# A change to a kernel

A Trainium2 kernel in raw Bass. Each change is traced through the code before it is run; then its result is given, and at the end why.

## The inputs

The reference program's inputs, by name, type and shape:

~~~text
x: float32 [64, 64, 1024]
cond_128: float32 [64, 128]
fside_S_0: float32 [64]
L0_cond_weight: float32 [64, 16, 9]
L0_cond_c_weight: float32 [64, 128]
L0_ffn_kernel: float32 [1024, 1024]
L0_ffn_bias: float32 [1024]
~~~

## The kernel

This version passes the check below.

~~~python
from contextlib import ExitStack
import concourse.bass as bass
from concourse import mybir
ALU = mybir.AluOpType
ACT = mybir.ActivationFunctionType
F32 = mybir.dt.float32
F32R = mybir.dt.float32r
BF16 = mybir.dt.bfloat16
I16 = mybir.dt.int16
AX_X = mybir.AxisListType.X
P = 128
N, C, L = 64, 64, 1024
GROUPS, TAPS, C_DIM = 4, 9, 128
CG = C // GROUPS
Q = P // CG
BLOCKS = L // Q
WIN = BLOCKS + 1
PAD = TAPS // 2
NS = P // CG
TILES = N // NS * GROUPS
F = 1024
HALF = 512
NH = HALF // BLOCKS
JH = HALF // P
TINY = 2.0 ** -126
LAG, LATE, CATCH_UP = 2, 5, (10, 15, 20)
XWIN, XSPLIT, LEVELS, YRING, ORING, RSRING = 4, 3, 6, 6, 6, 8
KB = F // P
K_INT = 4
ACT_K = (0, 1, 4, 5, 6, 7)
DVE_K = (2, 3)
WHOLE = 28
WARM = 2
LAST = TILES - 1
def build(nc, xw, xr, wt, cond_t, cw_t, cond_bias, ker, bias, out):
    with ExitStack() as ctx:
        def sb(name, shape, dt):
            return ctx.enter_context(nc.sbuf_tensor(name, shape, dt))
        def ps(name, shape, dt=F32):
            return ctx.enter_context(nc.psum_tensor(name, shape, dt))
        def sem(name):
            return ctx.enter_context(nc.semaphore(name))
        ident = sb("ident", [P, P], F32)
        ident_b = sb("ident_b", [P, P], BF16)
        ones = sb("ones", [P, P], F32)
        mask = sb("mask", [P, NS], F32)
        mask_q = sb("mask_q", [P, NS], F32)
        same = sb("same", [P, CG], F32)
        same_b = sb("same_b", [P, Q, CG], F32)
        warm = sb("warm", [P, 2], F32)
        select = sb("select", [P, N], F32R)
        w_raw = sb("w_raw", [P, 2, Q, GROUPS, CG], F32)
        w_hi = sb("w_hi", [P, 2, GROUPS, Q, CG], F32R)
        w_lo = sb("w_lo", [P, 2, GROUPS, Q, CG], F32R)
        condt = sb("condt", [C_DIM, N], F32)
        cond2 = sb("cond2", [C_DIM, 2, N], F32)
        cwt = sb("cwt", [C_DIM, C], F32)
        cbias = sb("cbias", [1, C], F32)
        ctx_r = sb("ctx_r", [P, C], F32R)
        ctx2 = sb("ctx2", [P, GROUPS, Q, CG], F32R)
        k_raw = sb("k_raw", [P, KB, Q * P], F32)
        k_max = sb("k_max", [P, KB], F32)
        k_scale = sb("k_scale", [P, KB], F32)
        k_inv = sb("k_inv", [P, KB], F32)
        k_int = sb("k_int", [P, K_INT, Q * P], I16)
        k_scale_b = sb("k_scale_b", [P, F], F32)
        kq = sb("kq", [P, Q, F], BF16)
        b_row = sb("b_row", [P, F], F32)
        b_stat = sb("b_stat", [P, 4], F32)
        b_int = sb("b_int", [P, F], I16)
        bq = sb("bq", [P, F], F32)
        xwin = sb("xwin", [P, XWIN, NS * WIN], F32)
        x_hi = sb("x_hi", [P, XSPLIT, NS, WIN], F32R)
        x_lo = sb("x_lo", [P, XSPLIT, NS, WIN], F32R)
        col_max = sb("col_max", [P, 2, NS, Q], F32)
        inv8 = sb("inv8", [P, 2, NS], F32)
        picked = sb("picked", [P, 2, NS], F32)
        row_scale = sb("row_scale", [P, RSRING], F32)
        a_int = sb("a_int", [P, 2, NS * BLOCKS], I16)
        a_t = sb("a_t", [P, LEVELS, Q, NS, CG], BF16)
        y = sb("y", [P, YRING, F], F32)
        y_max = sb("y_max", [P, 2], F32)
        last_max = sb("last_max", [P, 2], F32)
        y_scale = sb("y_scale", [P, 2], F32)
        y_inv = sb("y_inv", [P, 2], F32)
        y_int = sb("y_int", [P, 2, F], I16)
        o_sb = sb("o_sb", [P, ORING, F], F32)
        conv_ps = ps("conv_ps", [P, 2, 2, HALF])
        dense_ps = ps("dense_ps", [P, 2, HALF])
        small_ps = ps("small_ps", [P, HALF])
        spread_ps = small_ps[:, 0:NS * Q]
        cmax_ps = small_ps[:, NS * Q:NS * Q + NS]
        rmax_ps = small_ps[:, NS * Q + NS:NS * Q + 2 * NS]
        turn_ps = ps("turn_ps", [P, NS, P], I16)
        turn_f32 = turn_ps[:].rearrange("b j p -> b (j p)").bitcast(F32)
        s = {name: sem(name) for name in (
            "cond_in", "b_in", "ones_made", "ident_made", "ident_b_made", "warm_made",
            "mask_made", "mask_q_made", "same_made", "same_b_made", "select_made", "cond_made", "ctx_mm",
            "ctx_rounded", "ctx_made", "w_hi_made", "w_lo_made",
            "k_max_made", "k_scale_made", "k_inv_made", "k_rounded_dve", "k_rounded_act",
            "k_turned", "k_taken", "b_max_made", "b_scale_made", "b_inv_made",
            "b_rounded", "b_made",
            "hi_made", "lo_made", "conv_made", "col_max_made", "col_max_masked",
            "max_spread", "row_max_made", "picked_made", "inv_made", "a_rounded", "a_rounded_dve", "a_turned",
            "a_made", "dense_made0", "dense_made1", "scaled0", "scaled1", "biased0", "biased1", "biased_last", "biased0_pool",
            "y_max_made", "y_scale_made", "y_inv_made", "y_rounded", "y_dequantised", "o_made", "last_max", "last_rounded", "last_made")}
        w_in = [sem(f"w_in{i}") for i in range(2)]
        xwin_in = [sem(f"xwin_in{i}") for i in range(XWIN)]
        k_in = [sem(f"k_in{i}") for i in range(KB // 2)]
        x_in = [sem(f"x_in{i}") for i in range(ORING)]
        stored = [sem(f"stored{i}") for i in range(ORING)]
        def conv_cols(at):
            return conv_ps[:, at].rearrange("p h (n b) -> p (h n) b", b=BLOCKS)
        block = ctx.enter_context(nc.Block())
        def wait(eng, name, value):
            if value > 0:
                eng.wait_ge(s[name] if isinstance(name, str) else name, value)
        def there(t):
            return 0 <= t < TILES
        def half(h):
            return slice(h * HALF, (h + 1) * HALF)
        def second_step(t):
            return t + LATE - sum(t >= t0 for t0 in CATCH_UP)
        def seconds(k):
            return [t for t in range(TILES) if second_step(t) == k]
        def outs(k):
            return [t for t in seconds(k - 2) if t < LAST]
        def pool_adds(t, h):
            return t < LAST and (h == 1 or t > LAST - 3)
        def dense_bank(t, h):
            return conv_ps[:, (LAST + 1) % 2, h, :] if t == LAST - 1 else dense_ps[:, h, :]
        def nth(t, ring):
            return 16 * (t // ring + 1)
        def k_bank(user):
            if user == 2:
                return turn_f32
            return dense_ps[:, 0 if user in (0, 3) else 1, :]
        K_USERS = (0, 1, "scale0", 2, 3, 4, 5, 6, 7, "scale1")
        def k_taken_of(what):
            return K_USERS.index(what) + 1 if what in K_USERS else 0
        @block.sync
        def _(sp):
            def load_k(pair):
                sp.dma_start(k_raw[:, 2 * pair:2 * pair + 2, :],
                             ker[2 * pair:2 * pair + 2].rearrange("f p d -> p f d")
                             ).then_inc(k_in[pair], 16)
            def load_xwin(t):
                wait(sp, "lo_made", t - XWIN + 1)
                sp.dma_start(xwin[:, t % XWIN, :], xw[t]).then_inc(xwin_in[t % XWIN], 16)
            for ch in range(2):
                sp.dma_start(w_raw[:, ch].rearrange("p q g o -> p (q g o)"), wt[ch]
                             ).then_inc(w_in[ch], 16)
            load_xwin(0)
            load_k(0)
            load_k(1)
            load_xwin(1)
            load_xwin(2)
            sp.dma_start(b_row[:], bias.partition_broadcast(P)).then_inc(s["b_in"], 16)
            load_xwin(3)
            load_k(2)
            load_k(3)
            def load_x(t):
                at = t % ORING
                if t >= ORING:
                    sp.wait_ge(stored[at], nth(t - ORING, ORING))
                sp.dma_start(o_sb[:, at, :], xr[t]).then_inc(x_in[at], 16)
            def store(t):
                sp.wait_ge(s["o_made"], t + 1)
                sp.dma_start(out[t], o_sb[:, t % ORING, :]).then_inc(stored[t % ORING], 16)
            def store_last():
                for h in range(2):
                    sp.wait_ge(s["last_made"], h + 1)
                    sp.dma_start(out[LAST][:, half(h)], o_sb[:, LAST % ORING, half(h)]
                                 ).then_inc(stored[LAST % ORING], 16)
            for k in range(1, second_step(LAST) + 3):
                if XWIN <= k + XWIN - 1 < TILES:
                    load_xwin(k + XWIN - 1)
                if there(k - 3):
                    load_x(k - 3)
                for t in outs(k - 1):
                    store(t)
            store_last()
            for at in range(ORING):
                sp.wait_ge(stored[at], nth(LAST - (LAST - at) % ORING, ORING)
                           + 16 * (at == LAST % ORING))
        @block.gpsimd
        def _(pool):
            pool.memset(ones[:], 1.0).then_inc(s["ones_made"], 1)
            pool.wait_ge(s["ones_made"], 1)
            pool.affine_select(out=ident[:], in_=ones[:], compare_op=ALU.is_equal, fill=0.0,
                               base=0, pattern=[[-1, P]], channel_multiplier=1
                               ).then_inc(s["ident_made"], 1)
            def split_w(ch):
                pool.wait_ge(s["w_hi_made"], ch + 1)
                pool.tensor_tensor(w_lo[:, ch], w_raw[:, ch].rearrange("p q g o -> p g q o"),
                                   w_hi[:, ch].bitcast(F32), ALU.subtract
                                   ).then_inc(s["w_lo_made"], 1)
            def split(t):
                wait(pool, "hi_made", t + 1)
                wait(pool, "k_rounded_dve", 2 if t == 1 else 0)
                wait(pool, "conv_made", t - XSPLIT + 1)
                at = t % XSPLIT
                pool.tensor_tensor(x_lo[:, at].rearrange("p n b -> p (n b)"),
                                   xwin[:, t % XWIN, :],
                                   x_hi[:, at].bitcast(F32).rearrange("p n b -> p (n b)"),
                                   ALU.subtract).then_inc(s["lo_made"], 1)
            def add_bias(t, h):
                wait(pool, f"scaled{h}", t + 1)
                wait(pool, "b_made", 1)
                pool.tensor_tensor(y[:, t % YRING, half(h)], y[:, t % YRING, half(h)],
                                   bq[:, half(h)], ALU.add
                                   ).then_inc(s["biased1" if h else "biased0_pool"], 1)
            def add_x(t):
                at = t % ORING
                wait(pool, "y_dequantised", t + 1)
                pool.wait_ge(x_in[at], nth(t, ORING))
                pool.tensor_tensor(o_sb[:, at, :], y[:, t % YRING, :], o_sb[:, at, :], ALU.add
                                   ).then_inc(s["o_made"], 1)
            for ch in range(2):
                split_w(ch)
            for t in range(2):
                split(t)
            for k in range(second_step(LAST) + 2):
                for t in seconds(k - 1):
                    for h in range(2):
                        if pool_adds(t, h):
                            add_bias(t, h)
                if there(k + 2):
                    split(k + 2)
                for t in outs(k):
                    add_x(t)
        @block.scalar
        def _(act):
            act.dma_start(condt[:], cond_t).then_inc(s["cond_in"], 16)
            act.dma_start(cwt[:], cw_t).then_inc(s["cond_in"], 16)
            act.dma_start(cbias[:], cond_bias.unsqueeze(0)).then_inc(s["cond_in"], 16)
            act.wait_ge(s["ones_made"], 1)
            act.activation(warm[:], ones[:, 0:2], ACT.Copy, scale=ones[:, 2:3]
                           ).then_inc(s["warm_made"], 1)
            act.wait_ge(s["ident_made"], 1)
            act.copy(ident_b[:], ident[:]).then_inc(s["ident_b_made"], 1)
            for part in range(2):
                rows = slice(part * N, (part + 1) * N)
                act.copy(select[rows, :], ident[rows, rows]).then_inc(s["select_made"], 1)
            act.wait_ge(s["cond_in"], 48)
            act.copy(cond2[:], condt[:].unsqueeze(1).to_broadcast([C_DIM, 2, N])
                     ).then_inc(s["cond_made"], 1)
            for ch in range(2):
                act.wait_ge(w_in[ch], 16)
                act.copy(w_hi[:, ch], w_raw[:, ch].rearrange("p q g o -> p g q o")
                         ).then_inc(s["w_hi_made"], 1)
            def round_x(t):
                wait(act, xwin_in[t % XWIN], nth(t, XWIN))
                wait(act, "conv_made", t - XSPLIT + 1)
                wait(act, "lo_made", t - XSPLIT + 1)
                act.copy(x_hi[:, t % XSPLIT].rearrange("p n b -> p (n b)"),
                         xwin[:, t % XWIN, :]).then_inc(s["hi_made"], 1)
            def k_round(fb):
                act.wait_ge(s["k_inv_made"], fb // 2 + 1)
                act.activation(k_int[:, fb % K_INT], k_raw[:, fb, :], ACT.Copy,
                               scale=k_inv[:, fb:fb + 1]).then_inc(s["k_rounded_act"], 1)
            def k_take(user):
                act.wait_ge(s["k_turned"], user + 1)
                what = K_USERS[user]
                if what in ("scale0", "scale1"):
                    ins = act.copy(k_scale_b[:, half(int(what[-1]))], k_bank(user))
                else:
                    ins = act.copy(kq[:, :, what * P:(what + 1) * P],
                                   k_bank(user).bitcast(I16).rearrange("b (q f) -> b q f", q=Q))
                ins.then_inc(s["k_taken"], 1)
            def bias_levels():
                act.wait_ge(s["b_inv_made"], 1)
                act.activation(b_int[:], b_row[:], ACT.Copy, scale=b_stat[:, 2:3]
                               ).then_inc(s["b_rounded"], 1)
                act.wait_ge(s["b_rounded"], 1)
                act.activation(bq[:], b_int[:], ACT.Copy, scale=b_stat[:, 1:2]
                               ).then_inc(s["b_made"], 1)
            def take_levels(t):
                wait(act, "a_turned", t + 1)
                wait(act, "dense_made0", t - LEVELS + 1)
                wait(act, "dense_made1", t - LEVELS + 1)
                act.copy(a_t[:, t % LEVELS].rearrange("b q j o -> b j q o"),
                         turn_ps[:].rearrange("b j (q o) -> b j q o", q=Q)
                         ).then_inc(s["a_made"], 1)
            def round_levels(t):
                at = t % 2
                if t < WHOLE:
                    return
                wait(act, "inv_made", t + 1)
                wait(act, "a_turned", t - 1)
                for n in range(NS // 2, NS):
                    ins = act.activation(a_int[:, at, n * BLOCKS:(n + 1) * BLOCKS],
                                         conv_cols(at)[:, n, :], ACT.Copy,
                                         scale=inv8[:, at, n:n + 1])
                ins.then_inc(s["a_rounded"], 1)
            def quantise(t):
                wait(act, "y_inv_made", t + 1)
                wait(act, "y_dequantised", t - 1)
                act.activation(y_int[:, t % 2], y[:, t % YRING, :], ACT.Copy,
                               scale=y_inv[:, t % 2:t % 2 + 1]).then_inc(s["y_rounded"], 1)
                wait(act, "y_rounded", t + 1)
                act.activation(y[:, t % YRING, :], y_int[:, t % 2], ACT.Copy,
                               scale=y_scale[:, t % 2:t % 2 + 1]).then_inc(s["y_dequantised"], 1)
            def quantise_last():
                at = LAST % 2
                wait(act, "y_inv_made", LAST + 1)
                wait(act, "y_dequantised", LAST - 1)
                for h in range(2):
                    act.activation(y_int[:, at, half(h)], y[:, LAST % YRING, half(h)], ACT.Copy,
                                   scale=y_inv[:, at:at + 1]).then_inc(s["last_rounded"], 1)
            round_x(0)
            k_round(0)
            k_round(1)
            round_x(1)
            for user in range(5):
                k_take(user)
            round_x(2)
            take_levels(0)
            round_x(3)
            take_levels(1)
            round_x(4)
            bias_levels()
            take_levels(2)
            round_x(5)
            k_round(4)
            k_round(5)
            k_take(5)
            take_levels(3)
            k_take(6)
            round_x(6)
            k_round(6)
            k_round(7)
            k_take(7)
            take_levels(4)
            k_take(8)
            k_take(9)
            round_x(7)
            for k in range(6, second_step(LAST) + 2):
                if there(k - 1):
                    take_levels(k - 1)
                if there(k + 2):
                    round_x(k + 2)
                for t in outs(k)[:1]:
                    quantise(t)
                if there(k):
                    round_levels(k)
                for t in outs(k)[1:]:
                    quantise(t)
            quantise_last()
        @block.tensor
        def _(pe):
            def warm_up():
                for i in range(WARM):
                    pe.matmul(turn_f32.rearrange("p (i f) -> p i f", f=P), ident[:],
                              ident[:].unsqueeze(1).to_broadcast([P, JH, P]),
                              start=True, stop=True)
            pe.wait_ge(s["ident_made"], 1)
            warm_up()
            pe.wait_ge(s["cond_made"], 1)
            pe.matmul(small_ps[:, 0:C], cond2[:].rearrange("d p n -> d (p n)"), cwt[:],
                      start=True, stop=False)
            pe.matmul(small_ps[:, 0:C], ones[0:1, :], cbias[:], start=False, stop=True
                      ).then_inc(s["ctx_mm"], 1)
            warm_up()
            def terms(t, pairs):
                at, g, x_at = t % 2, t % GROUPS, t % XSPLIT
                for x, w in pairs:
                    if x is x_lo:
                        wait(pe, "lo_made", t + 1)
                    if t == 0 and w is w_lo:
                        pe.wait_ge(s["w_lo_made"], 2)
                    for ch in range(2):
                        for hs in range(2):
                            mm = pe.matmul(
                                conv_ps[:, at, hs, :].rearrange("p (n b) -> p n b", n=NH),
                                w[:, ch, g].rearrange("p q o -> p (q o)"),
                                x[:, x_at, hs * NH:(hs + 1) * NH, ch:ch + BLOCKS],
                                start=False, stop=False, skip_group_check=True)
                return mm
            def conv_start(t):
                at, g, n0 = t % 2, t % GROUPS, t // GROUPS * NS
                wait(pe, "a_rounded_dve", t - 1)
                wait(pe, "a_rounded", t - 1 - WHOLE)
                wait(pe, "hi_made", t + 1)
                for hs in range(2):
                    ns = slice(n0 + hs * NH, n0 + (hs + 1) * NH)
                    pe.matmul(
                        conv_ps[:, at, hs, :].rearrange("p (n b) -> p n b", n=NH),
                        ctx2[:, g].rearrange("k q o -> k (q o)"),
                        select[:, ns].unsqueeze(2).to_broadcast([P, NH, BLOCKS]),
                        start=True, stop=False, skip_group_check=True)
                terms(t, ((x_hi, w_hi),))
            def conv_rest(t):
                terms(t, ((x_hi, w_lo), (x_lo, w_hi))).then_inc(s["conv_made"], 1)
            def conv(t):
                conv_start(t)
                conv_rest(t)
            def spread_max(t):
                wait(pe, "col_max_masked", t + 1)
                if t == 0:
                    pe.wait_ge(s["same_b_made"], 1)
                pe.matmul(spread_ps, same_b[:].rearrange("p q o -> p (q o)"),
                          col_max[:, t % 2].rearrange("p n q -> p (n q)"),
                          start=True, stop=True).then_inc(s["max_spread"], 1)
            def turn_levels(t):
                wait(pe, "a_rounded_dve", t + 1)
                wait(pe, "a_rounded", t + 1 - WHOLE)
                wait(pe, "a_made", t)
                if t == 0:
                    pe.wait_ge(s["k_taken"], k_taken_of("scale0"))
                for j in range(NS):
                    mm = pe.transpose(turn_ps[:, j, :].bitcast(BF16),
                                      a_int[:, t % 2, j * BLOCKS:(j + 1) * BLOCKS].bitcast(BF16),
                                      ident_b[:])
                mm.then_inc(s["a_turned"], 1)
            def dense(t, h):
                wait(pe, "a_made", t + 1)
                if t < LAST - 1:
                    wait(pe, "scaled1" if h else "biased0", t)
                elif t == LAST:
                    wait(pe, f"scaled{h}", t - 1)
                if t == 0:
                    pe.wait_ge(s["k_taken"], len(K_USERS) * (h + 1) // 2)
                for q in range(Q):
                    mm = pe.matmul(dense_bank(t, h),
                                   a_t[:, t % LEVELS, q].rearrange("b j o -> b (j o)"),
                                   kq[:, q, half(h)], start=(q == 0), stop=(q == Q - 1))
                mm.then_inc(s[f"dense_made{h}"], 1)
            def k_turn(user):
                wait(pe, "k_taken", user if user >= 5 else (0, 0, 0, 1, 2)[user])
                what = K_USERS[user]
                if what in ("scale0", "scale1"):
                    h = int(what[-1])
                    pe.wait_ge(s["k_inv_made"], 2 * (h + 1))
                    for j in range(JH):
                        f = h * JH + j
                        mm = pe.matmul(k_bank(user)[:, j * P:(j + 1) * P],
                                       k_scale[:, f:f + 1].to_broadcast([P, P]), ident[:],
                                       start=True, stop=True)
                else:
                    if what in ACT_K:
                        pe.wait_ge(s["k_rounded_act"], ACT_K.index(what) + 1)
                    else:
                        pe.wait_ge(s["k_rounded_dve"], DVE_K.index(what) + 1)
                    for q in range(Q):
                        mm = pe.transpose(
                            k_bank(user).bitcast(BF16)[:, q * P:(q + 1) * P],
                            k_int[:, what % K_INT, q * P:(q + 1) * P].bitcast(BF16), ident_b[:])
                mm.then_inc(s["k_turned"], 1)
            pe.wait_ge(s["ident_b_made"], 1)
            pe.wait_ge(s["select_made"], 2)
            pe.wait_ge(s["ctx_made"], 2)
            def k_turns(first, last):
                for user in range(first, last + 1):
                    k_turn(user)
            conv(0)
            k_turns(0, 2)
            conv_start(1)
            spread_max(0)
            k_turns(3, 4)
            conv_rest(1)
            turn_levels(0)
            conv_start(2)
            spread_max(1)
            conv_rest(2)
            turn_levels(1)
            dense(0, 0)
            conv_start(3)
            spread_max(2)
            conv_rest(3)
            turn_levels(2)
            dense(1, 0)
            conv_start(4)
            spread_max(3)
            conv_rest(4)
            k_turn(5)
            turn_levels(3)
            k_turn(6)
            dense(2, 0)
            conv_start(5)
            spread_max(4)
            conv_rest(5)
            k_turn(7)
            turn_levels(4)
            k_turn(8)
            dense(3, 0)
            k_turn(9)
            spread_max(5)
            dense(0, 1)
            for k in range(6, TILES):
                again = seconds(k)
                conv(k)
                turn_levels(k - 1)
                if len(again) == 2:
                    dense(again[0], 1)
                dense(k - LAG, 0)
                spread_max(k)
                dense(again[-1], 1)
            dense(LAST - 1, 0)
            turn_levels(LAST)
            dense(LAST - 1, 1)
            dense(LAST, 0)
            dense(LAST, 1)
        @block.vector
        def _(dve):
            dve.wait_ge(s["ident_made"], 1)
            dve.tensor_reduce(mask[:], ident[:].rearrange("p (q o) -> p q o", q=Q), AX_X, ALU.add
                              ).then_inc(s["mask_made"], 1)
            dve.tensor_reduce(same[:], ident[:].rearrange("p (q o) -> p o q", q=Q), AX_X, ALU.add
                              ).then_inc(s["same_made"], 1)
            dve.wait_ge(s["mask_made"], 1)
            dve.tensor_scalar(mask_q[:], mask[:], 1.0 / 127, None, ALU.mult
                              ).then_inc(s["mask_q_made"], 1)
            dve.wait_ge(s["same_made"], 1)
            dve.tensor_copy(same_b[:], same[:].unsqueeze(1).to_broadcast([P, Q, CG])
                            ).then_inc(s["same_b_made"], 1)
            dve.wait_ge(s["ctx_mm"], 1)
            dve.tensor_copy(ctx_r[:], small_ps[:, 0:C]).then_inc(s["ctx_rounded"], 1)
            dve.wait_ge(s["ctx_rounded"], 1)
            dve.tensor_copy(ctx2[0:N], ctx_r[0:N].bitcast(F32).rearrange("k (g o) -> k g o", g=GROUPS)
                            .unsqueeze(2).to_broadcast([N, GROUPS, Q, CG])
                            ).then_inc(s["ctx_made"], 1)
            dve.tensor_tensor(
                ctx2[N:P],
                small_ps[N:P, 0:C].rearrange("k (g o) -> k g o", g=GROUPS)
                .unsqueeze(2).to_broadcast([N, GROUPS, Q, CG]),
                ctx_r[N:P].bitcast(F32).rearrange("k (g o) -> k g o", g=GROUPS)
                .unsqueeze(2).to_broadcast([N, GROUPS, Q, CG]), ALU.subtract
                ).then_inc(s["ctx_made"], 1)
            def k_levels(pair):
                fs = slice(2 * pair, 2 * pair + 2)
                dve.wait_ge(k_in[pair], 16)
                dve.tensor_reduce(k_max[:, fs], k_raw[:, fs, :], AX_X, ALU.max,
                                  apply_absolute_value=True).then_inc(s["k_max_made"], 1)
                dve.wait_ge(s["k_max_made"], pair + 1)
                for fb in (2 * pair, 2 * pair + 1):
                    dve.tensor_scalar(k_scale[:, fb:fb + 1], k_max[:, fb:fb + 1], 1.0 / 127, TINY,
                                      ALU.mult, ALU.max).then_inc(s["k_scale_made"], 1)
                dve.wait_ge(s["k_scale_made"], 2 * pair + 2)
                dve.reciprocal(k_inv[:, fs], k_scale[:, fs]).then_inc(s["k_inv_made"], 1)
                dve.wait_ge(s["k_inv_made"], pair + 1)
                for fb in (2 * pair, 2 * pair + 1):
                    if fb in DVE_K:
                        wait(dve, "k_taken", k_taken_of(fb - K_INT))
                        dve.tensor_scalar(k_int[:, fb % K_INT], k_raw[:, fb, :],
                                          k_inv[:, fb:fb + 1], None, ALU.mult
                                          ).then_inc(s["k_rounded_dve"], 1)
            def bias_scale():
                dve.wait_ge(s["b_in"], 16)
                dve.tensor_reduce(b_stat[:, 0:1], b_row[:], AX_X, ALU.max,
                                  apply_absolute_value=True).then_inc(s["b_max_made"], 1)
                dve.wait_ge(s["b_max_made"], 1)
                dve.tensor_scalar(b_stat[:, 1:2], b_stat[:, 0:1], 1.0 / 32767, TINY, ALU.mult,
                                  ALU.max).then_inc(s["b_scale_made"], 1)
                dve.wait_ge(s["b_scale_made"], 1)
                dve.reciprocal(b_stat[:, 2:3], b_stat[:, 1:2]).then_inc(s["b_inv_made"], 1)
            def scale_half(t, h):
                wait(dve, f"dense_made{h}", t + 1)
                if pool_adds(t, h):
                    wait(dve, "o_made", t - YRING + 1)
                    to = y[:, t % YRING, half(h)]
                else:
                    to = dense_bank(t, h)
                dve.scalar_tensor_tensor(out=to, in0=dense_bank(t, h),
                                         scalar=row_scale[:, t % RSRING:t % RSRING + 1],
                                         in1=k_scale_b[:, half(h)],
                                         op0=ALU.mult, op1=ALU.mult).then_inc(s[f"scaled{h}"], 1)
            def add_bias(t, h):
                wait(dve, f"scaled{h}", t + 1)
                wait(dve, "b_made", 1)
                wait(dve, "o_made", t - YRING + 1)
                dve.tensor_tensor(y[:, t % YRING, half(h)], dense_ps[:, h, :], bq[:, half(h)],
                                  ALU.add).then_inc(s["biased_last" if h else "biased0"], 1)
            def column_max(t):
                wait(dve, "conv_made", t + 1)
                dve.tensor_reduce(cmax_ps,
                                  conv_ps[:, t % 2].rearrange("p h (n b) -> p (h n) b", b=BLOCKS),
                                  AX_X, ALU.max, apply_absolute_value=True
                                  ).then_inc(s["col_max_made"], 1)
                wait(dve, "col_max_made", t + 1)
                wait(dve, "max_spread", t - 1)
                if t == 0:
                    dve.wait_ge(s["mask_q_made"], 1)
                dve.scalar_tensor_tensor(out=col_max[:, t % 2],
                                         in0=cmax_ps.unsqueeze(2).to_broadcast([P, NS, Q]),
                                         scalar=127 * TINY,
                                         in1=mask_q[:].unsqueeze(1).to_broadcast([P, NS, Q]),
                                         op0=ALU.max, op1=ALU.mult
                                         ).then_inc(s["col_max_masked"], 1)
            def levels(t):
                at, r_at = t % 2, t % RSRING
                wait(dve, "max_spread", t + 1)
                dve.tensor_reduce(rmax_ps, spread_ps.rearrange("p (n q) -> p n q", q=Q),
                                  AX_X, ALU.max).then_inc(s["row_max_made"], 1)
                wait(dve, "row_max_made", t + 1)
                dve.reciprocal(inv8[:, at], rmax_ps).then_inc(s["inv_made"], 1)
                wait(dve, "scaled1", t - RSRING + 1)
                dve.tensor_tensor_reduce(out=picked[:, at], in0=rmax_ps, in1=mask[:],
                                         scale=1.0, scalar=0.0, op0=ALU.mult, op1=ALU.add,
                                         accum_out=row_scale[:, r_at:r_at + 1]
                                         ).then_inc(s["picked_made"], 1)
                wait(dve, "inv_made", t + 1)
                wait(dve, "a_turned", t - 1)
                mine = NS if t < WHOLE else NS // 2
                dve.tensor_tensor(a_int[:, at, 0:mine * BLOCKS]
                                  .rearrange("p (n b) -> p n b", b=BLOCKS),
                                  conv_cols(at)[:, 0:mine, :],
                                  inv8[:, at, 0:mine].unsqueeze(2)
                                  .to_broadcast([P, mine, BLOCKS]), ALU.mult
                                  ).then_inc(s["a_rounded_dve"], 1)
            def scale_of(t):
                at = slice(t % 2, t % 2 + 1)
                wait(dve, "y_max_made", t + 1)
                wait(dve, "y_dequantised", t - 1)
                dve.tensor_scalar(y_scale[:, at], y_max[:, at], 1.0 / 127, TINY, ALU.mult,
                                  ALU.max).then_inc(s["y_scale_made"], 1)
                wait(dve, "y_scale_made", t + 1)
                dve.reciprocal(y_inv[:, at], y_scale[:, at]).then_inc(s["y_inv_made"], 1)
            def out_scale(t):
                at = slice(t % 2, t % 2 + 1)
                if pool_adds(t, 0):
                    wait(dve, "biased0_pool", t - LAST + 3)
                else:
                    wait(dve, "biased0", t + 1)
                wait(dve, "biased1", t + 1)
                dve.tensor_reduce(y_max[:, at], y[:, t % YRING, :], AX_X, ALU.max,
                                  apply_absolute_value=True).then_inc(s["y_max_made"], 1)
                scale_of(t)
            def add_x_last():
                at, o_at = LAST % 2, LAST % ORING
                dve.wait_ge(x_in[o_at], nth(LAST, ORING))
                for h in range(2):
                    dve.wait_ge(s["last_rounded"], h + 1)
                    dve.scalar_tensor_tensor(out=o_sb[:, o_at, half(h)], in0=y_int[:, at, half(h)],
                                             scalar=y_scale[:, at:at + 1],
                                             in1=o_sb[:, o_at, half(h)],
                                             op0=ALU.mult, op1=ALU.add
                                             ).then_inc(s["last_made"], 1)
            def maximum_last(h):
                wait(dve, "biased_last" if h else "biased0", 1 if h else LAST - 1)
                dve.tensor_reduce(last_max[:, h:h + 1], y[:, LAST % YRING, half(h)], AX_X, ALU.max,
                                  apply_absolute_value=True).then_inc(s["last_max"], 1)
            def out_scale_last():
                at = slice(LAST % 2, LAST % 2 + 1)
                dve.wait_ge(s["last_max"], 2)
                dve.tensor_reduce(y_max[:, at], last_max[:], AX_X, ALU.max
                                  ).then_inc(s["y_max_made"], 1)
                scale_of(LAST)
            k_levels(0)
            k_levels(1)
            column_max(0)
            bias_scale()
            levels(0)
            column_max(1)
            levels(1)
            column_max(2)
            scale_half(0, 0)
            levels(2)
            add_bias(0, 0)
            column_max(3)
            k_levels(2)
            scale_half(1, 0)
            levels(3)
            add_bias(1, 0)
            column_max(4)
            k_levels(3)
            scale_half(2, 0)
            levels(4)
            add_bias(2, 0)
            for k in range(5, TILES):
                again = seconds(k)
                column_max(k)
                if len(again) == 2:
                    scale_half(again[0], 1)
                for t in outs(k):
                    out_scale(t)
                scale_half(k - LAG, 0)
                levels(k)
                if not pool_adds(k - LAG, 0):
                    add_bias(k - LAG, 0)
                scale_half(again[-1], 1)
            out_scale(LAST - 3)
            scale_half(LAST - 1, 0)
            scale_half(LAST - 1, 1)
            out_scale(LAST - 2)
            scale_half(LAST, 0)
            add_bias(LAST, 0)
            maximum_last(0)
            out_scale(LAST - 1)
            scale_half(LAST, 1)
            add_bias(LAST, 1)
            maximum_last(1)
            out_scale_last()
            add_x_last()
def kernel(x, cond_128, fside_S_0, L0_cond_weight, L0_cond_c_weight, L0_ffn_kernel, L0_ffn_bias):
    import numpy as np
    import concourse.bacc as bacc
    from concourse.bass_utils import run_bass_kernel_spmd
    x = np.asarray(x).reshape(N // NS, NS, GROUPS, CG, L)
    padded = np.pad(x, ((0, 0),) * 4 + ((PAD, PAD),))
    windows = padded.reshape(N // NS, NS, GROUPS, CG, WIN, Q)[..., ::-1].transpose(0, 2, 5, 3, 1, 4)
    taps = np.asarray(L0_cond_weight).reshape(GROUPS, CG, CG, TAPS)[..., ::-1].transpose(2, 3, 0, 1)
    taps = np.pad(taps.reshape(CG, TAPS, C), ((0, 0), (Q - 1, Q - 1), (0, 0)))
    toeplitz = np.stack([np.stack([taps[:, Q * (1 - ch) + u:Q * (1 - ch) + u + Q]
                                   for u in range(Q)]) for ch in range(2)])
    turned = np.asarray(L0_ffn_kernel).reshape(P, Q, KB, P).transpose(2, 3, 1, 0)
    arrays = {
        "x_windows": windows.reshape(TILES, P, NS * WIN),
        "x_rows": x.transpose(0, 2, 1, 3, 4).reshape(TILES, P, L),
        "taps": toeplitz.reshape(2, P, Q * C),
        "cond_t": np.asarray(cond_128).T,
        "c_weight_t": np.asarray(L0_cond_c_weight).T,
        "cond_bias": np.asarray(fside_S_0),
        "ffn_kernel": turned.reshape(KB, P, Q * P),
        "ffn_bias": np.asarray(L0_ffn_bias),
    }
    arrays = {k: np.ascontiguousarray(v) for k, v in arrays.items()}
    nc = bacc.Bacc("TRN2", target_bir_lowering=False, num_devices=1)
    args = [nc.dram_tensor(k, v.shape, mybir.dt.from_np(v.dtype), kind="ExternalInput").ap()
            for k, v in arrays.items()]
    out = nc.dram_tensor("out", (TILES, P, F), F32, kind="ExternalOutput").ap()
    build(nc, *args, out)
    got = run_bass_kernel_spmd(nc, [arrays], core_ids=[0]).results[0]["out"]
    return np.ascontiguousarray(got.reshape(N // NS, GROUPS, NS, CG, F).transpose(0, 2, 1, 3, 4)
                                ).reshape(N, C, F)
~~~

## The check

Each version is built for the chip and then run in the instruction-level simulator with its race detector on. The run must end, and the outputs must be finite and agree with the reference within bounds. A version can fail by a data race, a semaphore race, a deadlock, NaN or inf, wrong values, a read of memory that it has not written, or a refusal by the build. The simulator fills memory that was never written with NaN and refuses most reads of bytes that still belong to an earlier tile.

## Change 1, to the kernel above

~~~diff
--- before.py
+++ after.py
@@ -102,7 +102,7 @@
             "b_rounded", "b_made",
             "hi_made", "lo_made", "conv_made", "col_max_made", "col_max_masked",
             "max_spread", "row_max_made", "picked_made", "inv_made", "a_rounded", "a_rounded_dve", "a_turned",
-            "a_made", "dense_made0", "dense_made1", "scaled0", "scaled1", "biased0", "biased1", "biased_last", "biased0_pool",
+            "a_made", "dense_made0", "dense_made1", "scaled0", "scaled1", "biased0", "biased1", "biased_last",
             "y_max_made", "y_scale_made", "y_inv_made", "y_rounded", "y_dequantised", "o_made", "last_max", "last_rounded", "last_made")}
         w_in = [sem(f"w_in{i}") for i in range(2)]
         xwin_in = [sem(f"xwin_in{i}") for i in range(XWIN)]
@@ -124,9 +124,9 @@
         def seconds(k):
             return [t for t in range(TILES) if second_step(t) == k]
         def outs(k):
-            return [t for t in seconds(k - 2) if t < LAST]
+            return [t for t in seconds(k - 1) if t < LAST]
         def pool_adds(t, h):
-            return t < LAST and (h == 1 or t > LAST - 3)
+            return h == 1 and t < LAST - 1
         def dense_bank(t, h):
             return conv_ps[:, (LAST + 1) % 2, h, :] if t == LAST - 1 else dense_ps[:, h, :]
         def nth(t, ring):
@@ -209,7 +209,7 @@
                 wait(pool, "b_made", 1)
                 pool.tensor_tensor(y[:, t % YRING, half(h)], y[:, t % YRING, half(h)],
                                    bq[:, half(h)], ALU.add
-                                   ).then_inc(s["biased1" if h else "biased0_pool"], 1)
+                                   ).then_inc(s["biased1"], 1)
             def add_x(t):
                 at = t % ORING
                 wait(pool, "y_dequantised", t + 1)
@@ -418,7 +418,7 @@
                 if t < LAST - 1:
                     wait(pe, "scaled1" if h else "biased0", t)
                 elif t == LAST:
-                    wait(pe, f"scaled{h}", t - 1)
+                    wait(pe, "scaled1" if h else "biased0", t - 1)
                 if t == 0:
                     pe.wait_ge(s["k_taken"], len(K_USERS) * (h + 1) // 2)
                 for q in range(Q):
@@ -569,7 +569,7 @@
                 wait(dve, f"scaled{h}", t + 1)
                 wait(dve, "b_made", 1)
                 wait(dve, "o_made", t - YRING + 1)
-                dve.tensor_tensor(y[:, t % YRING, half(h)], dense_ps[:, h, :], bq[:, half(h)],
+                dve.tensor_tensor(y[:, t % YRING, half(h)], dense_bank(t, h), bq[:, half(h)],
                                   ALU.add).then_inc(s["biased_last" if h else "biased0"], 1)
             def column_max(t):
                 wait(dve, "conv_made", t + 1)
@@ -618,11 +618,11 @@
                 dve.reciprocal(y_inv[:, at], y_scale[:, at]).then_inc(s["y_inv_made"], 1)
             def out_scale(t):
                 at = slice(t % 2, t % 2 + 1)
-                if pool_adds(t, 0):
-                    wait(dve, "biased0_pool", t - LAST + 3)
+                wait(dve, "biased0", t + 1)
+                if pool_adds(t, 1):
+                    wait(dve, "biased1", t + 1)
                 else:
-                    wait(dve, "biased0", t + 1)
-                wait(dve, "biased1", t + 1)
+                    wait(dve, "biased_last", t - LAST + 2)
                 dve.tensor_reduce(y_max[:, at], y[:, t % YRING, :], AX_X, ALU.max,
                                   apply_absolute_value=True).then_inc(s["y_max_made"], 1)
                 scale_of(t)
@@ -637,7 +637,7 @@
                                              op0=ALU.mult, op1=ALU.add
                                              ).then_inc(s["last_made"], 1)
             def maximum_last(h):
-                wait(dve, "biased_last" if h else "biased0", 1 if h else LAST - 1)
+                wait(dve, "biased_last" if h else "biased0", 2 if h else TILES)
                 dve.tensor_reduce(last_max[:, h:h + 1], y[:, LAST % YRING, half(h)], AX_X, ALU.max,
                                   apply_absolute_value=True).then_inc(s["last_max"], 1)
             def out_scale_last():
@@ -676,12 +676,11 @@
                     out_scale(t)
                 scale_half(k - LAG, 0)
                 levels(k)
-                if not pool_adds(k - LAG, 0):
-                    add_bias(k - LAG, 0)
+                add_bias(k - LAG, 0)
                 scale_half(again[-1], 1)
-            out_scale(LAST - 3)
-            scale_half(LAST - 1, 0)
-            scale_half(LAST - 1, 1)
+            for h in range(2):
+                scale_half(LAST - 1, h)
+                add_bias(LAST - 1, h)
             out_scale(LAST - 2)
             scale_half(LAST, 0)
             add_bias(LAST, 0)
~~~

### Trace

1. The diff, in its order.
- The semaphore `biased0_pool` leaves the name list.
- `outs(k)` becomes `seconds(k - 1)`. This moves `out_scale`, `quantise`, `add_x` and `store`, and so touches the rings `y`, `y_int`, `y_scale` and `o_sb`.
- `pool_adds` becomes `h == 1 and t < LAST - 1`, so it holds for h=1 on tiles 0..29.
- Pool `add_bias` increments only `biased1`.
- `dense(31, h)` waits on `biased0` or `scaled1` at 30.
- DVE `add_bias` reads `dense_bank(t, h)`.
- `out_scale` waits on `biased0`, then on `biased1` or `biased_last`.
- `maximum_last` waits for 32 or 2.
- The main DVE loop calls `add_bias(k - LAG, 0)` always. The tail drops `out_scale(LAST - 3)` and adds `add_bias(30, h)`.

2. Schedule. `second_step` gives 0→5, 9→14, 10→14, 14 and 15→18, 19 and 20→22, 21→23, 29→31, 30→32, 31→33. New `outs`: outs(6)=[0], outs(15)=[9,10], outs(19)=[14,15], outs(23)=[19,20], outs(31)=[28], outs(32)=[29], outs(33)=[30], outs(34)=[]. Is any tile lost or doubled? The DVE loop k=5..31 runs `out_scale` for 0..28, and the tail runs 29 and 30. ACT loops k=6..34 and quantises 0..30, since outs(5) is empty. Pool loops 0..34 and adds x for 0..30. SP loops k=1..35 with `outs(k - 1)` and stores 0..30 at k=7..34. All four agree, so removing `out_scale(LAST - 3)` is right.

3. Who adds each bias half? DVE adds h=0 for tiles 0, 1, 2 before the loop, 3..29 in it (k-2 for k=5..31), and 30 and 31 in the tail. Pool adds h=1 for 0..29 through `seconds(k - 1)`; DVE adds h=1 for 30 and 31. Each half gets it once. Totals: `biased0` 32, `biased1` 30, `biased_last` 2, each from one engine. No remaining line names `biased0_pool`.

4. Wait values. `out_scale(29)` needs `biased0` 30 and `biased1` 30: reachable. `out_scale(30)` needs `biased0` 31 and `biased_last` 30-31+2=1, given by `add_bias(30, 1)`. `maximum_last(0)` waits for 32, `add_bias(31, 0)`; `maximum_last(1)` waits for 2, `add_bias(31, 1)`. A stale count cannot satisfy either one early, because these are the final increments.

5. Tile 30's bank. `dense_bank(30, h)` is `conv_ps[:, 0, h, :]`, since 32 % 2 = 0. Does `dense(30, 0)` overwrite convolution output still being read? PE has already passed `turn_levels(30)` in k=31, which waits `a_rounded_dve` ≥ 31 and `a_rounded` ≥ 3, so both DVE's and ACT's reads of conv slot 0 are complete. `conv(31)` writes slot 1. `scale_half(30, h)` now writes back in place in PSUM (F32, a legal 4-byte write, one PSUM input). `add_bias(30, h)` waits `scaled{h}` ≥ 31 and reads the same bank. Had it kept `dense_ps`, it would have read the wrong tile; the changed operand matches the writer.

6. Could DVE on `conv_ps[:, 0, 0]` collide with PE? While DVE works there PE writes `turn_ps`, `conv_ps[:, 0, 1]` and `dense_ps`, which are different 2 KiB banks. DVE waits `dense_made1` ≥ 31 before it touches the second. ACT's remaining conv read is tile 31 in slot 1.

7. `dense(31, 0)` overwrites `dense_ps[:, 0]`. Its last reader is `add_bias(29, 0)`, whose increment takes `biased0` to 30, exactly the wait. The old `scaled0` wait would have been too weak, since tile 29 h=0 is now scaled in place and read again. `dense(31, 1)` overwrites `dense_ps[:, 1]`, last read by `scale_half(29, 1)`, which writes to `y`; `scaled1` ≥ 30 covers it. For ordinary tiles, `dense(29, 0)` waits `biased0` ≥ 29, covering tile 28.

8. Does the earlier `outs` make a cycle at the start? DVE step 6: `out_scale(0)` needs `biased1` 1. Pool step 6 runs `add_bias(0, 1)` first, needing `scaled1` 1 from the end of DVE step 5, which needs `dense(0, 1)`, issued by PE before its loop. Pool's previous `split(7)` needs `hi_made` 8, from ACT's `round_x(7)` before its loop. ACT step 6 then does `take_levels(5)`, `round_x(8)`, `quantise(0)`; PE's `turn_levels(5)` needs `levels(5)` of DVE step 5. It closes.

9. Middle trip, k=14 and 15. DVE 14: `scale_half(9, 1)`, `out_scale(8)`, ..., `scale_half(10, 1)`. PE 14: `dense(9, 1)`, then `dense(12, 0)` with `biased0` 12 from DVE 13, then `dense(10, 1)` with `scaled1` 10 from early DVE 14. Pool 15 adds bias for 9 and 10 before `split(17)`. DVE 15 runs `out_scale(9)` and `out_scale(10)`; the latter waits `y_dequantised` ≥ 9, tile 8, done by ACT step 14. So slot 0 of `y_scale` and `y_inv` is free and no wait of DVE 15 depends on `quantise(10)`. PE's `conv(15)` needs `lo_made` 16, from Pool step 13. No cycle.

10. The end. ACT 31: `take_levels(30)`, `quantise(28)`, `round_levels(31)`. `quantise(28)` needs DVE step 31's `out_scale(28)`, which needs Pool step 31's `add_bias(28, 1)`; `levels(31)` follows on DVE and releases `round_levels(31)`. `turn_levels(31)` on PE needs both. DVE then blocks in `scale_half(30, 1)` on `dense(30, 1)`, which follows `turn_levels(31)`; that needs nothing DVE issues later. `out_scale(29)` needs Pool step 32's `add_bias(29, 1)`, behind `add_x(28)`, which needs `quantise(28)`. ACT 32 runs `take_levels(31)` before `quantise(29)`, so `dense(31, h)` is fed. It closes.

11. `y` ring. DVE `add_bias(30, h)` waits `o_made` ≥ 25, so tile 24 has left slot 0; `add_bias(31, h)` waits 26, for tile 25 in slot 1. Pool reaches `add_x(25)` in step 28. In the loop `add_bias(k - 2, 0)` needs tile k-8, added two Pool steps back or more. The reduce waits for both writers of its tile, and ACT follows through `y_inv_made`, so Pool's and DVE's writes both precede the `quantise` read.

12. SP. `load_x(t)` goes out at k=t+3 and waits for the store of t-6, issued at (t-6)+7=t+1 or earlier. Tightest use is t=21: load at SP 24, `add_x(21)` in Pool 24. The store in SP 23 blocks only on tile 18, whose `add_x` is in Pool 22. `load_x(30)` at SP 33 follows `store(29)` at SP 33's predecessor?

13. Correction of step 12: `store(29)` is in SP 33 itself, after `load_x(30)`, and `load_x(31)` comes in SP 34 before `store(30)`. `add_x(30)` in Pool 33 needs only the former load. `load_xwin(k + 3)` waits `lo_made` k, from Pool step k-3, while the store in SP step k-1 needs Pool step k-2, whose own windows were loaded before. No cycle.

14. Same-engine hazards. The Trainium skill's Vector engine page says that its DRAIN does not make a read-after-write safe. Each new pair has its semaphore: `scaled{h}` before `add_bias`, `biased0` and `biased_last` before the reduce, `y_max_made` and `y_scale_made` after it.

15. Weighing. Bias coverage, counts, bank reuse, rings and queue orders all close. The riskiest new access is `dense(31, 0)` over the bank that `add_bias(29, 0)` reads, closed by the wait on `biased0` at 30; next is tile 30's in-place scaling in `conv_ps`, closed by `turn_levels(30)`. The forecast is that the version passes.

Verdict before the run: it passes the check (chance of passing: 95 in 100).

### Result

The version passed the check. It also gave the right result on a Trainium2 chip.

## Why change 1 passed

A near version failed with a data race:

~~~text
PsumBankConflict: PSUM bank conflict (core 0): PE WRITE(dense_ps) and the earlier DVE READ(dense_ps) both use PSUM bank 4, partitions 0-31, and nothing orders them: the earlier instruction is DVE instruction #431 and engine PE is only synchronized with DVE instructions through #428.
Prior Instruction I-3665 : DVE TensorTensor wait:S[o_made]>=25 out=[dt.float32@y_set:[[6144, 128], [1, 512]]] in=[dt.float32@dense_ps_set:[[1024, 128], [1, 512]], dt.float32@bq_set:[[1024, 128], [1, 512]]] op=AluOpType.add  update:S[biased0]++1
[cut]
~~~

From that version to this one:

~~~diff
--- before.py
+++ after.py
@@ -570,5 +570,5 @@
                 wait(dve, "b_made", 1)
                 wait(dve, "o_made", t - YRING + 1)
-                dve.tensor_tensor(y[:, t % YRING, half(h)], dense_ps[:, h, :], bq[:, half(h)],
+                dve.tensor_tensor(y[:, t % YRING, half(h)], dense_bank(t, h), bq[:, half(h)],
                                   ALU.add).then_inc(s["biased_last" if h else "biased0"], 1)
             def column_max(t):
~~~

The change moves the h=0 bias of tile 30 from Pool to DVE. `dense_bank(30, h)` is `conv_ps[:, 0, h, :]`, and `scale_half` leaves its result there in place, so `add_bias` must read `dense_bank(t, h)`.

The near version read `dense_ps[:, h, :]`. Its message shows that access: `S[o_made]>=25` gives t=30 (30 - 6 + 1), the partition step 6144 of `y` is six slots of 1024, and `S[biased0]++1` gives h=0. The conflicting PE write is likely `dense(31, 0)`. The only DVE count that this dense waits for is `biased0` at 30, which `add_bias(29, 0)` supplies; `add_bias(30, 0)` makes it 31. Nothing orders PE behind the stray read, as the message says.

With `dense_bank`, tile 30's h=0 half is scaled in `conv_ps` and read from there by `add_bias`, which writes to `y`; PE does not write that bank again. The count of 30 then covers the last true reader of `dense_ps[:, 0, :]`. PE's earlier write to `conv_ps` slot 0 is safe because `turn_levels(30)` has waited for both rounding counts. The deciding rule comes from the code and the message: the next writer of a PSUM bank on another engine, in the same 32-partition quadrant, must be ordered behind its last reader, here by a wait that covers it.

The trace in hindsight. The forecast was right. Steps 5 and 7 decided it: the first matched the operand to its writer, the second tied `dense(31, 0)` to `add_bias(29, 0)`. Step 5 named the near version's wrong read but not the race it makes with PE. Step 12, "Tightest use is t=21", is false: tile 20 ties with it, since `load_x(20)` is in SP 23 and `add_x(20)` in Pool 23, and tiles 20 to 30 all have load and use in the same numbered step. Step 12's "follows `store(29)`" was corrected in step 13. Neither affects the outcome. The pass settles the doubts about queue cycles in steps 8 to 10 and 13 for the simulated run, and the chip run gave the right result.

To carry over. When work moves to another engine or helper, check that its operand names the bank the previous stage wrote for every special-cased tile. Then check that the next writer's wait count covers the last reader of each bank.
